# Row-maximum step of the windowed attention layer: one grouped PSUM reduction replaced by fused mask-add-and-max instructions per head

A Trainium2 kernel in raw Bass, reviewed for correctness before it was run.

## The reference

~~~python
import numpy as np
import jax
import jax.numpy as jnp
def _softmax(x, axis=-1):
    return jax.nn.softmax(x, axis=axis)
def _gelu(x):
    return jax.nn.gelu(x, approximate=True)
def _silu(x):
    return jax.nn.silu(x)
def _sigmoid(x):
    return jax.nn.sigmoid(x)
def _layernorm(x, axis=-1, eps=1e-05):
    m = jnp.mean(x, axis=axis, keepdims=True)
    v = jnp.var(x, axis=axis, keepdims=True)
    return (x - m) / jnp.sqrt(v + eps)
def _scatter_add(tgt, idx, src, axis=0):
    return tgt.at[idx].add(src)
def _segment_sum(src, seg, n):
    return jax.ops.segment_sum(src, seg, n)
kernel_name = 'mk_seq_postln_d2_jaxref_r4_ca66f6'
def setup_inputs(seed: int=0):
    np.random.seed(seed)
    _w = jnp.asarray
    def _L0_attn_setup():
        import jax, jax.numpy as jnp
        import numpy as np
        NUM_HEADS = 16
        WINDOW = 128
        def apply_rope(x):
            S, Dh = (x.shape[-2], x.shape[-1])
            half = Dh // 2
            inv_freq = 1.0 / 10000.0 ** (jnp.arange(half, dtype=jnp.float32) / half)
            ang = jnp.arange(S, dtype=jnp.float32)[:, None] * inv_freq[None, :]
            cos, sin = (jnp.cos(ang), jnp.sin(ang))
            x1, x2 = (x[..., :half], x[..., half:])
            return jnp.concatenate([x1 * cos - x2 * sin, x1 * sin + x2 * cos], axis=-1).astype(x.dtype)
        key = jax.random.key(seed)
        ks = jax.random.split(key, 5)
        D = 256
        B, S = (2, 512)
        w = 0.02
        return {'x': jax.random.normal(ks[0], (B, S, D), dtype=jnp.float32), 'Wq': jax.random.normal(ks[1], (D, D), dtype=jnp.float32) * w, 'bq': jnp.zeros((D,), dtype=jnp.float32), 'Wk': jax.random.normal(ks[2], (D, D), dtype=jnp.float32) * w, 'bk': jnp.zeros((D,), dtype=jnp.float32), 'Wv': jax.random.normal(ks[3], (D, D), dtype=jnp.float32) * w, 'bv': jnp.zeros((D,), dtype=jnp.float32), 'Wo': jax.random.normal(ks[4], (D, D), dtype=jnp.float32) * w, 'bo': jnp.zeros((D,), dtype=jnp.float32)}
    _L0_attn_in = _L0_attn_setup()
    def _L0_ffn_setup():
        import jax, jax.numpy as jnp
        import numpy as np
        DM, NE, ES, ESZ = (256, 16, 4, 64)
        BATCH, SEQ = (8, 512)
        key = jax.random.key(seed)
        k = jax.random.split(key, 5)
        scale = 0.02
        return {'x': jax.random.normal(k[0], (BATCH, SEQ, DM), dtype=jnp.float32), 'controller': jax.random.normal(k[1], (DM, NE, ES), dtype=jnp.float32) * scale, 'f1': jax.random.normal(k[2], (DM, NE, ES, ESZ), dtype=jnp.float32) * scale, 'f2': jax.random.normal(k[3], (NE, ES, ESZ, DM), dtype=jnp.float32) * scale, 'bias': jax.random.normal(k[4], (NE, ES, ESZ), dtype=jnp.float32) * scale}
    _L0_ffn_in = _L0_ffn_setup()
    def _L1_attn_setup():
        import jax, jax.numpy as jnp
        import numpy as np
        B, N, C = (4, 1024, 256)
        H = 16
        D = C // H
        EPS = 1e-06
        def _feature_map(x):
            return jax.nn.elu(x) + 1.0
        key = jax.random.key(seed)
        k1, k2, k3, k4 = jax.random.split(key, 4)
        x = jax.random.normal(k1, (B, N, C), dtype=jnp.float32)
        Wqkv = jax.random.normal(k2, (3 * C, C), dtype=jnp.float32) * 0.02
        Wproj = jax.random.normal(k3, (C, C), dtype=jnp.float32) * 0.02
        bproj = jax.random.normal(k4, (C,), dtype=jnp.float32) * 0.02
        return {'x': x, 'Wqkv': Wqkv, 'Wproj': Wproj, 'bproj': bproj}
    _L1_attn_in = _L1_attn_setup()
    def _L1_ffn_setup():
        import jax, jax.numpy as jnp
        import numpy as np
        B, T, D, E, H = (4, 512, 256, 4, 8)
        EPS = 1e-05
        def _uniform(k, shape, bound):
            return jax.random.uniform(k, shape, jnp.float32, -bound, bound)
        def _layernorm(x, w, b):
            mu = jnp.mean(x, axis=-1, keepdims=True)
            var = jnp.mean(jnp.square(x - mu), axis=-1, keepdims=True)
            return (x - mu) * jax.lax.rsqrt(var + EPS) * w + b
        key = jax.random.key(seed)
        ks = jax.random.split(key, 12)
        wb = np.sqrt(6.0 / D) / np.sqrt(6.0)
        wb = 1.0 / np.sqrt(D)
        return {'x': jax.random.normal(ks[0], (B, T, D), jnp.float32), 'router_prob': jax.random.uniform(ks[1], (B, T, E), jnp.float32), 'norm_w': jnp.ones((D,), jnp.float32), 'norm_b': jnp.zeros((D,), jnp.float32), 'q_w': _uniform(ks[2], (D, D), wb), 'q_b': _uniform(ks[3], (D,), wb), 'k_w': _uniform(ks[4], (D, D), wb), 'k_b': _uniform(ks[5], (D,), wb), 'v_w': _uniform(ks[6], (D, D), wb), 'v_b': _uniform(ks[7], (D,), wb), 'o_w': _uniform(ks[8], (D, D), wb), 'o_b': _uniform(ks[9], (D,), wb)}
    _L1_ffn_in = _L1_ffn_setup()
    _d = {'L0_attn_x': _L0_attn_in['x'], 'L0_attn_Wq': _L0_attn_in['Wq'], 'L0_attn_bq': _L0_attn_in['bq'], 'L0_attn_Wk': _L0_attn_in['Wk'], 'L0_attn_bk': _L0_attn_in['bk'], 'L0_attn_Wv': _L0_attn_in['Wv'], 'L0_attn_bv': _L0_attn_in['bv'], 'L0_attn_Wo': _L0_attn_in['Wo'], 'L0_attn_bo': _L0_attn_in['bo'], 'L0_ffn_controller': _L0_ffn_in['controller'], 'L0_ffn_f1': _L0_ffn_in['f1'], 'L0_ffn_f2': _L0_ffn_in['f2'], 'L0_ffn_bias': _L0_ffn_in['bias'], 'L1_attn_Wqkv': _L1_attn_in['Wqkv'], 'L1_attn_Wproj': _L1_attn_in['Wproj'], 'L1_attn_bproj': _L1_attn_in['bproj'], 'L1_ffn_router_prob': _L1_ffn_in['router_prob'], 'L1_ffn_norm_w': _L1_ffn_in['norm_w'], 'L1_ffn_norm_b': _L1_ffn_in['norm_b'], 'L1_ffn_q_w': _L1_ffn_in['q_w'], 'L1_ffn_q_b': _L1_ffn_in['q_b'], 'L1_ffn_k_w': _L1_ffn_in['k_w'], 'L1_ffn_k_b': _L1_ffn_in['k_b'], 'L1_ffn_v_w': _L1_ffn_in['v_w'], 'L1_ffn_v_b': _L1_ffn_in['v_b'], 'L1_ffn_o_w': _L1_ffn_in['o_w'], 'L1_ffn_o_b': _L1_ffn_in['o_b']}
    _x0 = _d['L0_attn_x']
    _d['L0_attn_x'] = jax.random.normal(jax.random.fold_in(jax.random.key(seed), 1), (8, 1024, 256), dtype=_x0.dtype)
    del _x0
    return _d
def reference(L0_attn_x, L0_attn_Wq, L0_attn_bq, L0_attn_Wk, L0_attn_bk, L0_attn_Wv, L0_attn_bv, L0_attn_Wo, L0_attn_bo, L0_ffn_controller, L0_ffn_f1, L0_ffn_f2, L0_ffn_bias, L1_attn_Wqkv, L1_attn_Wproj, L1_attn_bproj, L1_ffn_router_prob, L1_ffn_norm_w, L1_ffn_norm_b, L1_ffn_q_w, L1_ffn_q_b, L1_ffn_k_w, L1_ffn_k_b, L1_ffn_v_w, L1_ffn_v_b, L1_ffn_o_w, L1_ffn_o_b):
    def _L0_attn_ref(x, Wq, bq, Wk, bk, Wv, bv, Wo, bo):
        import jax, jax.numpy as jnp
        import numpy as np
        NUM_HEADS = 16
        WINDOW = 128
        def apply_rope(x):
            S, Dh = (x.shape[-2], x.shape[-1])
            half = Dh // 2
            inv_freq = 1.0 / 10000.0 ** (jnp.arange(half, dtype=jnp.float32) / half)
            ang = jnp.arange(S, dtype=jnp.float32)[:, None] * inv_freq[None, :]
            cos, sin = (jnp.cos(ang), jnp.sin(ang))
            x1, x2 = (x[..., :half], x[..., half:])
            return jnp.concatenate([x1 * cos - x2 * sin, x1 * sin + x2 * cos], axis=-1).astype(x.dtype)
        B, S, D = x.shape
        H = NUM_HEADS
        Dh = D // H
        def proj(W, b):
            y = jnp.einsum('bsd,ed->bse', x, W) + b
            return y.reshape(B, S, H, Dh).transpose(0, 2, 1, 3)
        q = apply_rope(proj(Wq, bq)) * Dh ** (-0.5)
        k = apply_rope(proj(Wk, bk))
        v = proj(Wv, bv)
        scores = jnp.einsum('bhqd,bhkd->bhqk', q, k)
        idx = jnp.arange(S)
        rel = idx[None, :] - idx[:, None]
        blocked = (rel > 0) | (rel < -WINDOW)
        scores = jnp.where(blocked[None, None], -jnp.inf, scores)
        probs = jax.nn.softmax(scores, axis=-1)
        out = jnp.einsum('bhqk,bhkd->bhqd', probs, v)
        out = out.transpose(0, 2, 1, 3).reshape(B, S, D)
        return jnp.einsum('bsd,ed->bse', out, Wo) + bo
    def _L0_ffn_ref(x, controller, f1, f2, bias):
        import jax, jax.numpy as jnp
        import numpy as np
        DM, NE, ES, ESZ = (256, 16, 4, 64)
        BATCH, SEQ = (8, 512)
        ne = controller.shape[1]
        d = x.shape[-1]
        grouped = x.reshape(x.shape[:-2] + (-1, ne, d))
        logits = jnp.einsum('...btd,des->...btes', grouped, controller)
        tie = jnp.linspace(0.0, 1e-06, ne, dtype=logits.dtype).reshape(ne, 1, 1)
        logits = logits + tie
        perm = (logits == jnp.max(logits, axis=-3, keepdims=True)).astype(x.dtype)
        sel = jnp.einsum('...btd,...btes->...besd', grouped, perm)
        inner = jax.nn.relu(jnp.einsum('...besd,desf->...besf', sel, f1) + bias)
        inter = jnp.einsum('...besf,esfd->...besd', inner, f2)
        out = jnp.einsum('...besd,...btes->...btd', inter, perm)
        return out.reshape(x.shape)
    def _L1_attn_ref(x, Wqkv, Wproj, bproj):
        import jax, jax.numpy as jnp
        import numpy as np
        B, N, C = (4, 1024, 256)
        H = 16
        D = C // H
        EPS = 1e-06
        def _feature_map(x):
            return jax.nn.elu(x) + 1.0
        b, n, c = x.shape
        qkv = jnp.einsum('bnc,fc->bnf', x, Wqkv).reshape(b, n, 3, H, D)
        qkv = jnp.transpose(qkv, (2, 0, 3, 1, 4))
        q, k, v = (qkv[0], qkv[1], qkv[2])
        q = _feature_map(q)
        k = _feature_map(k)
        kv = jnp.einsum('bhnd,bhne->bhde', k, v)
        k_sum = k.sum(axis=2)
        z = 1.0 / (jnp.einsum('bhnd,bhd->bhn', q, k_sum)[..., None] + EPS)
        out = jnp.einsum('bhnd,bhde->bhne', q, kv) * z
        out = jnp.transpose(out, (0, 2, 1, 3)).reshape(b, n, c)
        out = jnp.einsum('bnc,oc->bno', out, Wproj) + bproj
        return out
    def _L1_ffn_ref(x, router_prob, norm_w, norm_b, q_w, q_b, k_w, k_b, v_w, v_b, o_w, o_b):
        import jax, jax.numpy as jnp
        import numpy as np
        B, T, D, E, H = (4, 512, 256, 4, 8)
        EPS = 1e-05
        def _uniform(k, shape, bound):
            return jax.random.uniform(k, shape, jnp.float32, -bound, bound)
        def _layernorm(x, w, b):
            mu = jnp.mean(x, axis=-1, keepdims=True)
            var = jnp.mean(jnp.square(x - mu), axis=-1, keepdims=True)
            return (x - mu) * jax.lax.rsqrt(var + EPS) * w + b
        e_cnt = router_prob.shape[2]
        b, t, d = x.shape
        n = t // e_cnt
        h = H
        scale = d ** (-0.5)
        qs, ks_, vs = ([], [], [])
        for e in range(e_cnt):
            xe = x[:, e * n:(e + 1) * n, :]
            xn = _layernorm(xe, norm_w, norm_b)
            m = d // 2 ** e
            xm = xn[..., :m]
            qs.append(jnp.einsum('bnm,dm->bnd', xm, q_w[:, :m]) + q_b)
            ks_.append(jnp.einsum('bnm,dm->bnd', xm, k_w[:, :m]) + k_b)
            vs.append(jnp.einsum('bnm,dm->bnd', xm, v_w[:, :m]) + v_b)
        q = jnp.concatenate(qs, axis=1)
        k = jnp.concatenate(ks_, axis=1)
        v = jnp.concatenate(vs, axis=1)
        dh = d // h
        q = q.reshape(b, t, h, dh).transpose(0, 2, 1, 3)
        k = k.reshape(b, t, h, dh).transpose(0, 2, 1, 3)
        v = v.reshape(b, t, h, dh).transpose(0, 2, 1, 3)
        attn = jnp.einsum('bhqd,bhkd->bhqk', q, k) * scale
        attn = jax.nn.softmax(attn, axis=-1)
        attn_out = jnp.einsum('bhqk,bhkd->bhqd', attn, v)
        attn_out = attn_out.transpose(0, 2, 1, 3).reshape(b, t, d)
        outs = []
        for e in range(e_cnt):
            sl = slice(e * n, (e + 1) * n)
            m = d // 2 ** e
            xm = attn_out[:, sl, :m]
            out = jnp.einsum('bnm,om->bno', xm, o_w[:m, :m]) + o_b[:m]
            pad = d - m
            if pad:
                out = jnp.pad(out, ((0, 0), (0, 0), (0, pad)))
            outs.append(out + x[:, sl, :])
        return jnp.concatenate(outs, axis=1)
    x = L0_attn_x
    x = _layernorm(x + _L0_attn_ref(x, L0_attn_Wq, L0_attn_bq, L0_attn_Wk, L0_attn_bk, L0_attn_Wv, L0_attn_bv, L0_attn_Wo, L0_attn_bo), axis=-1)
    x = _layernorm(x + _L0_ffn_ref(x, L0_ffn_controller, L0_ffn_f1, L0_ffn_f2, L0_ffn_bias), axis=-1)
    x = _layernorm(x + _L1_attn_ref(x, L1_attn_Wqkv, L1_attn_Wproj, L1_attn_bproj), axis=-1)
    x = _layernorm(x + _L1_ffn_ref(x, L1_ffn_router_prob, L1_ffn_norm_w, L1_ffn_norm_b, L1_ffn_q_w, L1_ffn_q_b, L1_ffn_k_w, L1_ffn_k_b, L1_ffn_v_w, L1_ffn_v_b, L1_ffn_o_w, L1_ffn_o_b), axis=-1)
    return x
_drawn_inputs = setup_inputs
def setup_inputs(seed=0):
    import zlib
    import numpy as np
    out = dict(_drawn_inputs(seed))
    spreads = {'L0_attn_bq': (0.0, 0.8),
     'L0_attn_bk': (0.0, 0.8),
     'L0_attn_bv': (0.0, 0.1),
     'L0_attn_bo': (0.0, 0.1),
     'L1_ffn_norm_w': (1.0, 0.6),
     'L1_ffn_norm_b': (0.0, 0.8)}
    factors = {'L0_attn_Wq': 8.0,
     'L0_attn_Wk': 8.0,
     'L0_attn_Wv': 4.611,
     'L0_ffn_bias': 8.0,
     'L1_attn_Wqkv': 4.961,
     'L1_attn_Wproj': 5.053,
     'L1_attn_bproj': 3.096,
     'L1_ffn_q_w': 8.0,
     'L1_ffn_q_b': 8.0,
     'L1_ffn_k_w': 8.0,
     'L1_ffn_k_b': 64.0,
     'L1_ffn_v_w': 6.599,
     'L1_ffn_v_b': 8.0,
     'L1_ffn_o_w': 6.204,
     'L1_ffn_o_b': 15.791}
    for name, (base, spread) in spreads.items():
        noise = np.random.default_rng([zlib.crc32(name.encode()), seed]).standard_normal(out[name].shape)
        drawn = base * np.exp(spread * noise) if base else spread * noise
        out[name] = jnp.asarray(drawn.astype(out[name].dtype))
    for name, factor in factors.items():
        out[name] = (out[name] * factor).astype(out[name].dtype)
    return out
~~~

## The kernel before

This version passed the check below.

Parts that the change does not touch are left out, as marked.

~~~python
import itertools
from contextlib import ExitStack
import concourse.bass as bass
from concourse import mybir
f32 = mybir.dt.float32
f32r = mybir.dt.float32r
bf16 = mybir.dt.bfloat16
ACT = mybir.ActivationFunctionType
ALU = mybir.AluOpType
AX = mybir.AxisListType.X
P = 128
NSEQ, T, D = 8, 1024, 256
NT = T // P
LN_EPS = 1e-5
class Semaphores:
    def __init__(self, nc, ctx):
        self.nc, self.ctx, self.given = nc, ctx, []
        ctx.callback(self.clear)
    def __call__(self, name):
        self.given.append(self.ctx.enter_context(self.nc.semaphore(name)))
        return self.given[-1]
    def clear(self):
# ... lines 23 to 26 left out
def allocators(nc, ctx, semaphores, layer):
    def sb(name, shape, dtype=f32):
        return ctx.enter_context(nc.sbuf_tensor(f"{layer}_{name}", shape, dtype))
    def ps(name, shape, dtype=f32):
        return ctx.enter_context(nc.psum_tensor(f"{layer}_{name}", shape, dtype))
# ... lines 32 to 80 left out
class LayerNorm:
# ... lines 82 to 105 left out
    def reciprocal_root(self, pool, b, use):
        pool.wait_ge(self.aggregated, self.count(b, use) * self.tiles)
        pool.tensor_scalar(self.mv[:, :, 1], self.mv[:, :, 1], LN_EPS, None, ALU.add).then_inc(self.var_ready, 1)
        pool.wait_ge(self.var_ready, self.count(b, use))
        pool.tensor_tensor(self.rstd[:, :], self.mv[:, :, 1], self.half[:, :], ALU.pow).then_inc(self.rstd_ready, 1)
# ... lines 111 to 123 left out
class Opening:
    def __init__(self, sb, sem):
        self.ident = sb("ident", [P, P]); self.xn = sb("xn", [P, NT, D]); self.xT = sb("xT", [P, T]); self.ones = sb("ones", [P, 32])
        self.setup = sem("setup"); self.ident_loaded = sem("ident_loaded"); self.x_loaded = Signal(sem("x_loaded"), 1, 16)
        self.ln = LayerNorm(sb, sem, "first", self.setup, 1)
        self.shift = sb("shift", [P, NT]); self.shifted = [sem("scaled"), sem("shift_ready")]
    def memsets(self, dve):
# ... lines 131 to 150 left out
class Schedule:
# ... lines 152 to 176 left out
            for signal, count in self.reader(was[1:]):
                signal.wait(pe, X - step[0] + i // size + was[0], count)
        return self.slot(step, X)
    def left(self):
        n, size, slots = len(self.slots), len(self.plan), {}
        for B in range(-self.offsets[-1], self.blocks - self.offsets[0]):
            for i, step in enumerate(self.plan):
                if 0 <= B + step[0] < self.blocks:
                    slots[(B * size + i) % n] = [(s.sem, s.count(B + step[0], count)) for s, count in self.reader(step[1:])]
        return [slots[i] for i in range(n)]
    def put(self, step, instruction):
        self.filled[step[0]].by(instruction)
    def loop(self, eng, piece):
        def body(B):
            for step in self.steps:
                if 0 <= B + step[0] < self.blocks:
                    piece(step, B + step[0], (B + step[0]) // 2, B % 2 ^ step[0] % 2, B)
        reach = [s[0] for s in self.steps]
        for B in range(-max(reach), self.blocks - min(reach)):
            body(B)
def window_attention_layer(nc, block, semaphores, x_in, y_out, wq_in, wk_in, bq_in, bk_in, wvT, bv_in, woT, bo_in, cos_in, sin_in,
                           mask_in, maskT_in, ident_in, ident16_in, scratch):
    H, DH = 16, 16
    BT = 4
    BW = BT * P
    HG = 4
    NHG = H // HG
    HR = DH // 2
    NBLOCK = NSEQ * NT // BT
    NP = H // 2
    ROWS = 3 * DH
    HALF = P // 2
    SCALE = float(DH) ** -0.5
    CH = D // P
    begun = {1: [(2, "split q", 0)], 2: [(2, "split k", 0)], 3: [(2, "stack k", 0)]}
    front = {0: [(-1, "aoT", 1), (2, "xT", 0), (2, "xT", 1), (2, "q", 0)],
             1: [(2, "k", 0), (0, "again", 0)],
             2: [(0, "bias", 0), (-1, "proj", 0), (-1, "statistics", 0)],
             3: [(-1, "normalise", 0), (0, "aoT", 0), (1, "v", 0)]}
    steps = [(3, "load", 0)]
    for i in range(BT):
        on, tn = divmod(i + 3, BT)
        ot, tt = divmod(i + 1, BT)
        steps += merged([(0, "pv", NHG * i + g) for g in range(NHG)], [(on, "nat", NHG * tn + g) for g in range(NHG)],
                        begun.get(i, []))
        steps += [(0, "oT", i)]
        steps += merged([(ot, "tr", NHG * tt + g) for g in range(NHG)], [(on, "maxT", tn), (on, "place", tn), (0, "back", i)], front[i])
        if i == 2:
            steps += [(2, "stack q", 0)]
    slotted = ("xT", "q", "k", "v", "nat", "maxT", "tr", "back", "aoT", "proj")
    with ExitStack() as ctx:
        sb, ps, sem = allocators(nc, ctx, semaphores, "l0a")
        consts = sem("consts"); setup = sem("setup")
        ident = sb("ident", [P, P]); ident16 = sb("ident16", [P, P], bf16)
        mask = sb("mask", [P, 2, P], bf16)
        maskT = sb("maskT", [P, 2, P], bf16)
        wq = sb("wq", [P, CH, D]); wk = sb("wk", [P, CH, D]); wv = sb("wv", [P, CH, D]); wo = sb("wo", [P, CH, D])
        bq = sb("bq", [P, 2]); bk = sb("bk", [P, 2]); bv = sb("bv", [P, D]); bo = sb("bo", [P, D])
        cos = sb("cos", [P, T]); sin = sb("sin", [P, T])
        x = sb("x", [P, 2, BT, D])
        total = sb("total", [P, 2, BT, D])
        xT = sb("xT", [P, 2, CH, BW])
        turned = sb("turned", [P, 4, BW])
        rot = turned[:, 0::2, :]
        as_given = [turned[:, w, :].rearrange("p (c n) -> p c n", c=CH) for w in range(2)]
        hi = sb("hi", [P, 2, 2, BW], f32r); lo = sb("lo", [P, 2, 2, BW], f32r)
        Qs = sb("Qs", [P, NP, T], f32r)
        Ks = sb("Ks", [P, NP, T], f32r)
        V = sb("V", [P, NT, H, 2 * DH])
        probs = sb("probs", [P, 2, H, 2, P])
        oT = sb("oT", [P, 4, P])
        recip = sb("recip", [P, BT, H])
        ao = sb("ao", [P, BT, D]); aoT = sb("aoT", [P, CH, BW])
        rowmax = sb("rowmax", [P, BT, 2, NP])
        maxT = sb("maxT", [H, 2, P], f32r)
        ln = LayerNorm(sb, sem, "ln", setup, 1, BT)
        schedule = Schedule(steps, slotted, [ps(f"slot{i}", [P, 1024]) for i in range(3)], NBLOCK)
        arrived = schedule.arrived
        O = [ps(f"O{i}", [P, 4, P]) for i in range(2)]
        def signal(name, per, step=1):
            return Signal(sem(name), per, step)
        x_loaded = [signal(f"x_loaded{i}", 1, 16) for i in range(2)]
        x_again = signal("x_again", 1, 16); stored = signal("stored", 1, 16)
        filled = {o: signal(f"filled{o - schedule.offsets[0]}", sum(s[0] == o for s in schedule.plan))
                  for o in schedule.offsets}
        xT_ready = signal("xT_ready", CH); biased = signal("biased", 1)
        turned_ready = signal("turned_ready", 8); rot_ready = signal("rot_ready", 4)
        hi_ready = signal("hi_ready", 2); lo_ready = signal("lo_ready", 2)
        v_ready = signal("v_ready", 1)
        bounced = {w: signal(f"bounced_{w}", 2, 16) for w in "qk"}
        stacked = {w: signal(f"stacked_{w}", 6, 16) for w in "qk"}
        max_ready = signal("max_ready", BT * NHG); maxT_ready = signal("maxT_ready", BT)
        placed = [signal(f"placed{t}", BT, 16) for t in range(2)]
        exp_ready = signal("exp_ready", BT * NHG); pv_done = signal("pv_done", BT * NHG)
        oT_ready = signal("oT_ready", BT); recip_ready = signal("recip_ready", BT); ao_ready = signal("ao_ready", BT)
        aoT_ready = signal("aoT_ready", 2); summed = signal("summed", 1)
        def reader(name):
            kind, n = name
            return [{"nat": (max_ready, n + 1), "maxT": (maxT_ready, n + 1), "tr": (exp_ready, n + 1),
                    "back": (ao_ready, n + 1), "aoT": (aoT_ready, n + 1), "proj": (summed, 1),
                    "xT": (xT_ready, n + 1), "q": (turned_ready, 4), "k": (turned_ready, 8), "v": (v_ready, 1)}[kind]]
        schedule.signals(filled, reader)
        NCONST = 12 + 2 * HR
        NSETUP = 8
        def by_pair(slot):
            return slot[:, :].rearrange("p (s j a q) -> p s j a q", s=2, j=2, a=2)
        @block.sync
        def _(sp):
            x_loaded[0].by(sp.dma_start(x[:, 0, :, :], tokens(x_in, 0)[:, 0:BT, :]))
            for dst, src in ((ident, ident_in), (ident16, ident16_in), (cos, cos_in), (sin, sin_in)):
                sp.dma_start(dst[:, :], src).then_inc(consts, 16)
            for dst, src in ((mask, mask_in), (maskT, maskT_in)):
                sp.dma_start(dst[:, :, :], src.rearrange("p (a n) -> p a n", a=2)).then_inc(consts, 16)
            for dst, src in ((as_given[0], wq_in), (as_given[1], wk_in), (wv[:, :, :], wvT), (wo[:, :, :], woT)):
                sp.dma_start(dst, src.rearrange("(c p) n -> p c n", p=P)).then_inc(consts, 16)
            for dst, src in ((bv, bv_in), (bo, bo_in)):
                sp.dma_start(dst[:, :], on_all_partitions(src, D)).then_inc(consts, 16)
            for s in (*x_loaded, x_again, stored, *bounced.values(), *stacked.values()):
                s.start(sp)
            sp.wait_ge(setup, NSETUP)
            def piece(step, X, seq, n, B):
                _, kind, i = step
                def block_of(dram):
                    return tokens(dram, seq)[:, BT * n:BT * n + BT, :]
                if kind == "load" and X:
                    xT_ready.wait(sp, X - 2)
                    alone(sp)
                    x_loaded[n].by(sp.dma_start(x[:, n, :, :], block_of(x_in)))
                if kind == "again":
                    stored.wait(sp, X - 2)
                    alone(sp)
                    x_again.by(sp.dma_start(total[:, n, :, :], block_of(x_in)))
                if kind in ("split q", "split k"):
                    w = kind[-1]
                    i = "qk".index(w)
                    stacked[w].wait(sp, X - 2)
                    alone(sp)
                    lo_ready.wait(sp, X, i + 1)
                    for part, source in enumerate((hi, lo)):
                        bounced[w].by(sp.dma_start(scratch[i, part, n].rearrange("(r d) s j t -> (d s j) r t", r=2),
                                                   words(source[:, i, :, :])))
                if kind in ("stack q", "stack k"):
                    w = kind[-1]
                    i = "qk".index(w)
                    exp_ready.wait(sp, X - 2)
                    alone(sp)
                    bounced[w].wait(sp, X)
                    for s in range(2):
                        for term, part in enumerate((0, 1, 0) if w == "q" else (0, 0, 1)):
                            first = HALF * s + term
                            dst = (Qs, Ks)[i][first:first + ROWS - 2:3, :, BW * n:BW * n + BW]
                            stacked[w].by(sp.dma_start(words(dst), scratch[i, part, n, :, s, :, :]))
                if kind == "normalise":
# ... lines 330 to 334 left out
        def _(pool):
# ... lines 336 to 342 left out
            def piece(step, X, seq, n, B):
                _, kind, i = step
                if kind == "bias":
                    x_again.wait(pool, X)
                    biased.by(pool.tensor_tensor(total[:, n, :, :], total[:, n, :, :], each_tile(bo, BT), ALU.add))
                if kind in ("q", "k"):
                    i = "qk".index(kind)
                    turned_ready.wait(pool, X, 4 * i + 2)
                    rot_ready.by(pool.tensor_tensor(rot[:, 0, :], turned[:, 0, :], turned[:, 1, :], ALU.subtract))
                    turned_ready.wait(pool, X, 4 * i + 4)
                    rot_ready.by(pool.tensor_tensor(rot[:, 1, :], turned[:, 2, :], turned[:, 3, :], ALU.add))
                if kind in ("split q", "split k"):
                    i = "qk".index(kind[-1])
# ... lines 356 to 364 left out
            for s in (xT_ready, hi_ready, exp_ready, oT_ready, aoT_ready, *placed):
                s.start(act)
            for dst, src in ((bq, bq_in), (bk, bk_in)):
                for d in range(HR):
                    act.dma_start(dst[H * d:H * d + H, :], src.rearrange("(j s d) r -> d s j r", s=2, d=HR)[d, :, :, :])\
                        .then_inc(consts, 16)
            act.wait_ge(setup, NSETUP)
            act.wait_ge(consts, 16 * NCONST)
            def piece(step, X, seq, n, B):
                _, kind, i = step
                if kind == "xT":
                    xT_ready.by(act.copy(xT[:, n, i, :], arrived(act, X, step)[:, 0:BW]))
                if kind in ("split q", "split k"):
                    i = "qk".index(kind[-1])
                    bounced["qk"[i]].wait(act, X - 1)
                    rot_ready.wait(act, X, 2 * i + 2)
                    hi_ready.by(act.copy(hi[:, i, :, :], rot[:, :, :]))
                if kind == "tr":
                    t, g = i // NHG, i % NHG
                    s = by_pair(arrived(act, X, step)).rearrange("p s j a q -> p (s j) a q")
                    pv_done.wait(act, X if t else X - 1, NHG * ((t - 1) % BT) + g + 1)
                    reach = 1 if n and t == BT - 1 else 2
                    exp_ready.by(act.activation(probs[:, t % 2, HG * g:HG * g + HG, 0:reach, :], s[:, :, 0:reach, :],
                                                ACT.Exp, scale=SCALE))
                if kind == "place":
                    maxT_ready.wait(act, X, i + 1)
                    tok = BW * n + P * i
                    for s in range(2):
                        placed[i % 2].by(act.dma_start(words(Qs[HALF * s + ROWS:HALF * s + ROWS + 1, :, tok:tok + P]),
                                                       words(maxT[NP * s:NP * s + NP, i % 2, :])))
                if kind == "oT":
                    pv_done.wait(act, X, NHG * i + NHG)
                    schedule.wait_filled(act, X if i else X - 1, ("back", (i - 1) % BT))
                    oT_ready.by(act.copy(oT[:, :, :], O[i % 2][:, :, :]))
                if kind == "aoT":
                    s = arrived(act, X, step)[:, 0:2 * CH * P].rearrange("p (c n) -> p c n", c=CH)
                    aoT_ready.by(act.copy(aoT[:, :, 2 * P * i:2 * P * i + 2 * P], s))
            schedule.loop(act, piece)
        @block.vector
        def _(dve):
            dve.memset(V[:, :, :, :], 1.0).then_inc(setup, 1)
            dve.memset(ln.half[:, :], -0.5).then_inc(setup, 1)
            for s in (turned_ready, v_ready, max_ready, maxT_ready, recip_ready, ao_ready, summed):
                s.start(dve)
            dve.wait_ge(consts, 16 * NCONST)
            for w, given in zip((wq, wk), as_given):
                for s in range(2):
                    to = w[:, :, :].rearrange("p c (r d s j) -> p (c r) d s j", r=2, d=HR, s=2)[:, :, :, s, :]
                    dve.tensor_copy(to, given.rearrange("p c (r j s d) -> p (c r) d s j", r=2, s=2, d=HR)[:, :, :, s, :])\
                        .then_inc(setup, 1)
            dve.wait_ge(setup, NSETUP)
            def piece(step, X, seq, n, B):
                _, kind, i = step
                cols = slice(BW * n, BW * n + BW)
                if kind in ("q", "k"):
                    i = "qk".index(kind)
                    bias = (bq, bk)[i]
                    s = arrived(dve, X, step)
                    hi_ready.wait(dve, X if i else X - 1, 1 if i else 2)
                    lo_ready.wait(dve, X if i else X - 1, 1 if i else 2)
                    for j, (r, table) in enumerate(((0, cos), (1, sin), (0, sin), (1, cos))):
                        turned_ready.by(dve.scalar_tensor_tensor(turned[:, j, :], s[:, BW * r:BW * r + BW],
                                                                 bias[:, r:r + 1], table[:, cols], ALU.add, ALU.mult))
                if kind == "v":
                    s = arrived(dve, X, step)
                    pv_done.wait(dve, X - 1, NHG)
                    for t in range(BT):
                        last = dve.tensor_tensor(V[:, BT * n + t, :, 0:DH],
                                                 s[:, D * t:D * t + D].rearrange("p (h d) -> p h d", h=H),
                                                 bv[:, :].rearrange("p (h d) -> p h d", h=H), ALU.add)
                    v_ready.by(last)
                if kind == "nat":
                    t, g = i // NHG, i % NHG
                    s = arrived(dve, X, step)[:, :].rearrange("p (s j k) -> p s j k", s=2, j=2)
                    first = 0 if n or t else P
                    max_ready.by(dve.reduce_max(rowmax[:, t, :, 2 * g:2 * g + 2], s[:, :, :, first:2 * P], AX))
                if kind == "maxT":
                    s = arrived(dve, X, step)
                    placed[i % 2].wait(dve, X - (i < 2), ((i - 2) % BT // 2 + 1) * 2)
                    maxT_ready.by(dve.tensor_copy(maxT[:, i % 2, :], s[0:H, 0:P]))
                if kind == "back":
                    s = arrived(dve, X, step)[:, 0:512].rearrange("p (h d) -> p h d", h=H)
                    recip_ready.by(dve.reciprocal(recip[:, i, :], s[:, :, DH]))
                    recip_ready.wait(dve, X, i + 1)
                    ao_ready.by(dve.tensor_tensor(ao[:, i, :].rearrange("p (h d) -> p h d", h=H), s[:, :, 0:DH],
                                                  recip[:, i, :].unsqueeze(2).broadcast_to([P, H, DH]), ALU.mult))
                if kind == "proj":
                    s = arrived(dve, X, step)
                    biased.wait(dve, X)
                    summed.by(dve.tensor_tensor(total[:, n, :, :], s[:, :].rearrange("p (t n) -> p t n", t=BT),
                                                total[:, n, :, :], ALU.add))
                if kind == "statistics":
                    summed.wait(dve, X)
                    ln.statistics(dve, total[:, n, :, :], X, 0)
                if kind == "normalise":
                    ln.normalise(dve, total[:, n, :, :], total[:, n, :, :], X, 0)
            schedule.loop(dve, piece)
        @block.tensor
        def _(pe):
            mm = nc.tensor.matmul
            for s in (*filled.values(), pv_done):
                s.start(pe)
            pe.wait_ge(setup, NSETUP)
            pe.wait_ge(consts, 16 * NCONST)
            def piece(step, X, seq, n, B):
                _, kind, i = step
                t, g = i // NHG, i % NHG
                tile = BT * n + t
                if kind == "pv":
                    exp_ready.wait(pe, X, i + 1)
                    if i == 0:
                        v_ready.wait(pe, X)
                    if g == 0:
                        oT_ready.wait(pe, X if t >= 2 else X - 1, (t - 2) % BT + 1)
                    back = 1 if tile else 0
                    for a in range(back, -1, -1):
                        for j in range(HG):
                            last = mm(O[t % 2][32 * j:32 * j + 32, g, :], V[:, tile - a, HG * g + j, :],
                                      probs[:, (t - a) % 2, HG * g + 2 * (j % 2) + j // 2, a, :],
                                      start=a == back, stop=a == 0, tile_position=(0, 32 * j))
                    pv_done.by(last)
                if kind not in slotted:
                    return
                if kind == "xT":
                    x_loaded[n].wait(pe, X // 2)
                if kind == "q":
                    xT_ready.wait(pe, X)
                if kind == "nat" and i == 0:
                    stacked["q"].wait(pe, X)
                    stacked["k"].wait(pe, X)
                if kind == "maxT":
                    max_ready.wait(pe, X, NHG * i + NHG)
                if kind == "tr" and g == 0:
                    placed[t % 2].wait(pe, X, 2 * (t // 2 + 1))
                    if t < BT - 1:
                        placed[(t + 1) % 2].wait(pe, X, 2 * ((t + 1) // 2 + 1))
                    elif n == 0:
                        placed[0].wait(pe, X + 1, 2)
                if kind == "back":
                    oT_ready.wait(pe, X, i + 1)
                if kind == "aoT":
                    ao_ready.wait(pe, X, 2 * i + 2)
                if kind == "proj":
                    aoT_ready.wait(pe, X)
                s = schedule.use(pe, X, step, B)
                if kind == "xT":
                    for tt in range(BT):
                        last = nc.tensor.transpose(s[:, P * tt:P * tt + P], x[:, n, tt, P * i:P * i + P], ident[:, :])
                if kind in ("q", "k"):
                    w = wq if kind == "q" else wk
                    for r in range(2):
# ... lines 516 to 523 left out
                if kind in ("nat", "tr"):
                    o = by_pair(s)
                    here = slice(P * tile, P * tile + P)
                    if kind == "nat":
                        reach = slice(0 if tile else 1, 2)
                        rows, table, left, right = ROWS, mask, Qs, Ks
                        moving = slice(P * (tile - 1 + reach.start), P * tile + P)
                    else:
# ... lines 532 to 552 left out
                if kind == "maxT":
                    last = nc.tensor.transpose(s[0:H, 0:P], rowmax[:, i, :, :].rearrange("p s j -> p (s j)"), ident[:, :])
                if kind == "back":
                    for gg in range(NHG):
# ... lines 557 to 569 left out
def token_choice_layer(nc, block, semaphores, x_in, y_out, controller, f1_in, f2_in, f1_bias, tie_in, ident_in, scratch):
    G = 16
    E, F = 64, 64
    EH = E // 2
    TT = 2 * NT
    NG = TT * P // G
    J = P // EH
    NQ = NG // J
    CH = D // P
    TP = TT // 2
    PAIRS = EH // 2
    HB = 8
    IN = PAIRS // 2
    NC = TT // 4
    NB = NSEQ // 2
# ... lines 585 to 607 left out
    with ExitStack() as ctx:
# ... lines 609 to 654 left out
        NCONST = 3
        NSETUP = 3
# ... lines 657 to 788 left out
        def _(dve):
# ... lines 790 to 794 left out
            def mark(X, half):
                marks, top = choice[:, half, :, :], best[:, half, :]
                rated.wait(dve, X, half + 1)
                best_ready.by(dve.reduce_max(top, marks, AX))
                best_ready.wait(dve, X, half + 1)
                choice_ready.by(dve.tensor_tensor(marks, marks, top.unsqueeze(2).broadcast_to([P, NQ, G]), ALU.is_equal))
            def piece(step, X, seq, n, B):
# ... lines 802 to 804 left out
                if kind == "logits":
# ... lines 806 to 808 left out
                    for half in range(2):
                        spread_ready[half].wait(dve, X - 1)
                        alone(dve)
                        rated.by(dve.tensor_tensor(choice[:, half, :, :], s[:, half, :, :],
                                                   tie[:, :].unsqueeze(1).broadcast_to([P, NQ, G]), ALU.add))
                    mark(X, 0)
                if kind == "second":
# ... lines 816 to 828 left out
                if kind == "h":
                    s = arrived(dve, X, step)
                    for n in range(HB):
                        p = HB * i + n
                        hidden_free(dve, X, p)
                        hidden_odd.by(dve.tensor_scalar(hidden[64:128, p % 8, :], s[64:128, NG * n:NG * n + NG],
                                                        b1[64:128, p:p + 1], 0.0, ALU.add, ALU.max))
                if kind == "inter":
                    s = arrived(dve, X, step)
                    e = 4 * (i % IN)
                    inter_odd.by(dve.tensor_copy(wide[:, e + 1:e + 4:2, :], s[:, 512:1024].rearrange("p (e d) -> p e d", e=2)))
                if kind == "out":
# ... lines 841 to 846 left out
                    if i >= NC:
                        summed.wait(dve, X, i - NC + 1)
                    summed.by(dve.tensor_tensor(part, s, part, ALU.add))
                    if i >= NC:
                        summed.wait(dve, X, i + 1)
# ... lines 852 to 941 left out
def linear_attention_layer(nc, block, semaphores, tail, opening, x_in, y_out, wqkvT, wprojT, bproj, ident_in, head_blocks_in):
    DH = 16
    HC = P // DH
    CH = D // P
    EPS = 1e-6
    W1 = P + HC
    PAIRS = NT // 2
    plan = [("xT", c) for c in range(CH)] + [("q", c) for c in range(CH)] + [("kv", g) for g in range(PAIRS)]
    plan += ["state"] + [("mix", g) for g in range(PAIRS)] + [("aoT", c) for c in range(CH)] + [("proj", g) for g in range(2)]
    with ExitStack() as ctx:
# ... lines 952 to 999 left out
        NCONST = 4
# ... lines 1001 to 1018 left out
        def _(pool):
# ... lines 1020 to 1022 left out
            def bias_x(st, b):
                pool.wait_ge(st.x_loaded, 16 * b + 16)
                pool.wait_ge(st.features, b * (CH + PAIRS) + 1)
                pool.tensor_tensor(st.sum[:, :, :], st.x[:, :, :], each_tile(bias), ALU.add).then_inc(st.biased, 1)
            def norm(st, b):
                st.ln.reciprocal_root(pool, b, 0)
# ... lines 1029 to 1074 left out
        def _(dve):
# ... lines 1076 to 1080 left out
            def feature(st, b, i, out, x, e):
                dve.wait_ge(st.exp_ready, b * (CH + PAIRS) + i + 1)
                dve.scalar_tensor_tensor(out, x, 0.0, e, ALU.max, ALU.add).then_inc(st.features, 1)
            def features_q(st, b):
                for c in range(CH):
# ... lines 1086 to 1097 left out
            def mix(st, b):
                for g in range(PAIRS):
                    s = arrived(dve, st, b, ("mix", g))[:, :].rearrange("p (t n) -> p t n", t=2)[:, :, 0:CH * W1]\
                        .rearrange("p t (c n) -> p t c n", c=CH)
                    z = st.z[:, g, :, :, :]
                    dve.tensor_scalar(z, s[:, :, :, P:W1], EPS, None, ALU.add).then_inc(st.den_ready, 1)
                    dve.wait_ge(st.den_ready, PAIRS * b + g + 1)
                    dve.reciprocal(z, z).then_inc(st.z_ready, 1)
# ... lines 1106 to 1112 left out
            def residual(st, b):
                for g in range(2):
                    s = arrived(dve, st, b, ("proj", g))[:, :].rearrange("p (t n) -> p t n", t=4)
                    dve.wait_ge(st.biased, b + 1)
                    part = st.sum[:, 4 * g:4 * g + 4, :]
                    dve.tensor_tensor(part, s, part, ALU.add).then_inc(st.summed, 1)
                dve.wait_ge(st.summed, 2 * b + 4)
                st.ln.statistics(dve, st.sum, b, 0)
# ... lines 1121 to 1210 left out
def nested_width_attention_layer(nc, block, semaphores, tail, opening, x_in, y_out, q_wT, q_b, k_wT, k_b, v_wT, v_b, o_wT, o_b, norm_w, norm_b, scratch):
    H, DH = 8, 32
    NE = 4
    QW = T // NE
    SCALE = float(D) ** -0.5
    width = [D >> e for e in range(NE)]
    BATCHES = [[(h, 0) for h in range(4)], [(h, 0) for h in range(4, 8)], [(h, 1) for h in range(4)],
               [(0, 2), (1, 2), (0, 3)]]
    UNITS = [u for batch in BATCHES for u in batch]
    FIRST = [sum(len(b) for b in BATCHES[:i]) for i in range(len(BATCHES))]
    NU, NB = len(UNITS), len(BATCHES)
    NSTAGE = 2 * NB
    HKT, SKT = NT // 2, NT // 4
    TR = [(FIRST[i] + u, half) for i in range(NB) for half in range(2) for u in range(len(BATCHES[i]))]
    OF_UNIT = [i for i in range(NB) for _ in BATCHES[i]]
    USED = {(c, "k"): T for c in range(2)} | {(0, "q"): T, (1, "q"): QW}
    PROJECTIONS = [("k", 0), ("q", 0), ("k", 1), ("q", 1)]
# ... lines 1228 to 1237 left out
    for s in range(NSTAGE):
# ... lines 1239 to 1248 left out
        if half:
            row = [step for at in row for step in ([at, (0, "add", FIRST[i] + at[2] - tr[0][2])] if at in tr else [at])]
            row[4:4] = [(placing[0], "place", placing[1])]
            for h in range(2):
# ... lines 1253 to 1260 left out
    with ExitStack() as ctx:
# ... lines 1262 to 1269 left out
        hi = sb("hi", [P, T], f32r); lo = sb("lo", [P, T], f32r)
        rowmax = sb("rowmax", [P, 2 * NU])
        maxT = sb("maxT", [8, 2, P], f32r)
        own_ln = LayerNorm(sb, sem, "own", opening.setup, 1)
# ... lines 1274 to 1277 left out
        V = sb("V", [P, 2, NT, D])
# ... lines 1279 to 1285 left out
        OS = [ps(f"os{i}", [P, 2, QW]) for i in range(2)]
        SHIFT_ROW = 3 * DH
# ... lines 1288 to 1311 left out
        NFIRST, NCONST = 6, 4
# ... lines 1313 to 1369 left out
        def _(pool):
# ... lines 1371 to 1379 left out
            def piece(step, X, seq, n, B):
# ... lines 1381 to 1384 left out
                if kind == "double":
                    pool.wait_ge(consts, 16 * NCONST)
                    x_again.wait(pool, X)
                    pool.tensor_tensor(total[:, :, :], total[:, :, :], total[:, :, :], ALU.add).then_inc(doubled, 1)
                    pool.wait_ge(doubled, X + 1)
                    for e in range(NE):
                        part = total[:, 2 * e:2 * e + 2, 0:width[e]]
                        x2_ready.by(pool.tensor_tensor(part, part, ob[:, 0:width[e]].unsqueeze(1).broadcast_to([P, 2, width[e]]), ALU.add))
                if kind == "add" and not at_end(X, OF_UNIT[i]):
                    b = OF_UNIT[i]
                    u = i - FIRST[b]
                    exp_done.wait(pool, X, TR.index((i, 1)) + 1)
                    sum_done.wait(pool, X if b else X - 1, b if b else NB)
                    halved.by(pool.tensor_tensor(added[:, u, :], probs[:, 0, u, :], probs[:, 1, u, :], ALU.add))
                    halved.wait(pool, X, i + 1)
                    add_done.by(pool.tensor_tensor(added[:, u, 0:SKT * QW], added[:, u, 0:SKT * QW], added[:, u, SKT * QW:HKT * QW], ALU.add))
                if kind == "root":
                    own_ln.reciprocal_root(pool, X, 0)
# ... lines 1403 to 1464 left out
        def _(dve):
# ... lines 1466 to 1478 left out
            def piece(step, X, seq, n, B):
# ... lines 1480 to 1486 left out
                if step[1:] == ("xT", 2):
                    s = arrived(dve, X, step)
                    v_ready.wait(dve, X - 1)
                    xT_ready[2].by(dve.tensor_scalar(xT[1][:, :], s[:, 0:QW], nw[:, 1:2], nb[:, 1:2], ALU.mult, ALU.add))
                if kind in ("k", "q"):
                    used = USED[(i, kind)]
# ... lines 1493 to 1497 left out
                    lo_ready.by(dve.scalar_tensor_tensor(lo[:, 0:used], s[:, 0:used], bias[:, i:i + 1],
                                                         hi[:, 0:used], ALU.add, ALU.subtract))
                if kind == "v":
                    s = arrived(dve, X, step)
                    if X == 0:
                        dve.wait_ge(consts, 16 * NCONST)
                    v_ready.by(dve.tensor_tensor(V[:, X % 2, 4 * i:4 * i + 4, :],
                                                 s[:, :].rearrange("p (t n) -> p t n", t=4), each_tile(vb, 4), ALU.add))
                if kind == "nat":
                    s = arrived(dve, X, step)
                    max_done.by(dve.reduce_max(rowmax[:, i:i + 1], s[:, :], AX))
                if kind == "mT":
                    units = 2 * len(BATCHES[i])
# ... lines 1511 to 1515 left out
                if step[1:] == ("out", 0):
                    s = arrived(dve, X, step)
                    x2_ready.wait(dve, X)
                    summed.by(dve.tensor_tensor(total[:, 0:2, :], s[:, 0:2 * D].rearrange("p (t n) -> p t n", t=2),
                                                total[:, 0:2, :], ALU.add))
                if step[1:] == ("out", 1):
                    s = arrived(dve, X, step)
                    col = 0
                    for e in range(1, NE):
                        w = width[e]
                        o = s[:, col:col + 2 * w].rearrange("p (t n) -> p t n", t=2)
                        col += 2 * w
                        summed.by(dve.tensor_tensor(total[:, 2 * e:2 * e + 2, 0:w], o, total[:, 2 * e:2 * e + 2, 0:w], ALU.add))
                if kind == "finish":
                    if i == 0:
# ... lines 1531 to 1536 left out
        def _(pe):
# ... lines 1538 to 1544 left out
            def piece(step, X, seq, n, B):
# ... lines 1546 to 1603 left out
                if kind == "xT":
                    first, tiles, c = ((0, 4, 0), (4, 4, 0), (0, 2, 1))[i]
                    for t in range(tiles):
                        last = nc.tensor.transpose(s[:, P * t:P * t + P], xn[:, first + t, P * c:P * c + P], ident[:, :])
                if kind in ("k", "q"):
                    w = wk if kind == "k" else wq
# ... lines 1610 to 1627 left out
                if kind == "mT":
                    cols = slice(2 * FIRST[i], 2 * FIRST[i] + 2 * len(BATCHES[i]))
                    last = nc.tensor.transpose(s[0:cols.stop - cols.start, 0:P], rowmax[:, cols], ident[:, :])
                if kind == "tr":
                    u, half = TR[i]
# ... lines 1633 to 1648 left out
def four_layers(nc, x, wq, wk, bq, bk, wv, bv, wo, bo, cos, sin, mask, maskT, ident, ident16,
                controller, f1, f2, f1_bias, tie, wqkv, wproj, bproj, head_blocks,
                q_w, q_b, k_w, k_b, v_w, v_b, o_w, o_b, norm_w, norm_b, out):
    def dram(name, shape):
        return nc.dram_tensor(name, shape, f32, kind="Internal").ap()
    x1, x2, x3 = (dram(f"x{i}", (NSEQ, T, D)) for i in (1, 2, 3))
    with ExitStack() as counting:
        semaphores = Semaphores(nc, counting)
        with nc.Block() as block:
            window_attention_layer(nc, block, semaphores, x, x1, wq, wk, bq, bk, wv, bv, wo, bo, cos, sin, mask, maskT, ident, ident16,
                                   dram("qk_rows", (2, 2, 2, 16, 2, 8, T // 2)))
    with ExitStack() as counting, ExitStack() as kept:
# ... lines 1661 to 1669 left out
def shape_constants():
# ... lines 1671 to 1681 left out
    return {
        "cos": np.ascontiguousarray(np.repeat(np.cos(ang).astype(np.float32).T, 16, axis=0)),
        "sin": np.ascontiguousarray(np.repeat(np.sin(ang).astype(np.float32).T, 16, axis=0)),
        "mask": np.concatenate([before(i[None, :], i[:, None]), own(i[None, :], i[:, None])], 1).astype(bf),
        "maskT": np.concatenate([own(i[:, None], i[None, :]), before(i[:, None], i[None, :])], 1).astype(bf),
        "ident": np.eye(P, dtype=np.float32), "ident16": np.eye(P, dtype=np.float32).astype(bf),
        "tie": np.linspace(0.0, 1e-6, 16, dtype=np.float32), "heads": heads,
    }
def kernel(**inputs):
# ... lines 1691 to 1698 left out
    args = [
        a["L0_attn_x"], a["L0_attn_Wq"][order].T, a["L0_attn_Wk"][order].T, column(a["L0_attn_bq"][order]),
        column(a["L0_attn_bk"][order]), a["L0_attn_Wv"].T, a["L0_attn_bv"], a["L0_attn_Wo"].T, a["L0_attn_bo"],
        c["cos"], c["sin"], c["mask"], c["maskT"], c["ident"], c["ident16"],
        a["L0_ffn_controller"].reshape(D, 64), a["L0_ffn_f1"].reshape(D, 64, 64), a["L0_ffn_f2"].reshape(64, 64, D),
        column(a["L0_ffn_bias"]), c["tie"],
# ... lines 1705 to 1710 left out
    for i, v in enumerate(args):
        v = np.ascontiguousarray(v)
        arrays[f"in_{i}_dram"] = v
        aps.append(nc.dram_tensor(f"in_{i}_dram", v.shape, mybir.dt.from_np(v.dtype), kind="ExternalInput").ap())
    out = nc.dram_tensor("out_dram", (NSEQ, T, D), f32, kind="ExternalOutput").ap()
# ... lines 1716 to 1719 left out
~~~

## The change

The window attention layer needs, for each query and head, the largest masked score, used as the softmax shift. The change computes it on VectorE with a fused elementwise add and max reduction. For each of the four head slices in a score slot, it adds the resident bf16 mask to the PSUM scores, discards the elementwise result into a scratch tile and writes the maximum straight into its `rowmax` column. The signal to the consumers still fires once per group, on the last of the four instructions.

~~~diff
--- before.py
+++ after.py
@@ -248,8 +248,9 @@
         recip = sb("recip", [P, BT, H])
         ao = sb("ao", [P, BT, D]); aoT = sb("aoT", [P, CH, BW])
         rowmax = sb("rowmax", [P, BT, 2, NP])
         maxT = sb("maxT", [H, 2, P], f32r)
+        junk = sb("junk", [P, 2 * P])
         ln = LayerNorm(sb, sem, "ln", setup, 1, BT)
         schedule = Schedule(steps, slotted, [ps(f"slot{i}", [P, 1024]) for i in range(3)], NBLOCK)
         arrived = schedule.arrived
         O = [ps(f"O{i}", [P, 4, P]) for i in range(2)]
@@ -436,9 +437,13 @@
                 if kind == "nat":
                     t, g = i // NHG, i % NHG
                     s = arrived(dve, X, step)[:, :].rearrange("p (s j k) -> p s j k", s=2, j=2)
                     first = 0 if n or t else P
-                    max_ready.by(dve.reduce_max(rowmax[:, t, :, 2 * g:2 * g + 2], s[:, :, :, first:2 * P], AX))
+                    for h in range(2):
+                        for j in range(2):
+                            last = dve.tensor_tensor_reduce(junk[:, first:2 * P], s[:, h, j, first:2 * P], mask[:, :, :].rearrange("p a n -> p (a n)")[:, first:2 * P],
+                                                     1.0, -3e38, ALU.add, ALU.max, rowmax[:, t, h, 2 * g + j:2 * g + j + 1])
+                    max_ready.by(last)
                 if kind == "maxT":
                     s = arrived(dve, X, step)
                     placed[i % 2].wait(dve, X - (i < 2), ((i - 2) % BT // 2 + 1) * 2)
                     maxT_ready.by(dve.tensor_copy(maxT[:, i % 2, :], s[0:H, 0:P]))
~~~

## The check

The check is the build for the chip, then a run in the instruction-level simulator with its race detector on. The run must end, and the outputs must be finite and agree with the reference within bounds. The ways it can end:

A. it passes
B. a data race: two accesses to the same memory (SBUF, PSUM or DRAM) that nothing orders, a PSUM bank conflict among them
C. a semaphore race: a wait that different increments can meet, or an increment or clear that is not ordered with a wait and can change what the wait sees
D. deadlock or hang: instructions wait on each other for ever, whether the build finds the cycle, the simulator stops, or the run times out
E. NaN or inf turns up in an output or on the way
F. wrong values: finite, but they differ from the reference by more than the check allows
G. a read of memory that was never written or still holds another tile's data, or an access out of bounds
H. the build refuses the kernel: no space, an operand or instruction that the hardware rules do not allow, or a check of the builder such as low-precision accumulation
I. the chip stops the program with an error

## The review, before the run

**Layout and indices.** The old reduction took `s[:, :, :, first:2 * P]` and wrote `rowmax[:, t, :, 2 * g:2 * g + 2]`. The new loops read `s[:, h, j, first:2 * P]` and write column `2 * g + j` of half `h`. These are the same four maxima in the same four places. The loops reuse neither `i`, `n`, `t` nor `g`.

**Mask alignment.** `mask` is `[before | own]`, query on the partition and key on the free axis. The slot's last axis is `(a q)`, with the previous tile first, so flattening `p a n -> p (a n)` matches the 256 score columns. Tile 0 has `first = P`. The matmul then writes only `reach = slice(1, 2)`, and both operands are cut at `P`, so no unwritten PSUM column is read.

**Numerics.** The PE still uses `mask` as its `nat` table, so blocked entries probably receive the mask twice. Allowed entries should gain 0, and the diagonal is always allowed, so the maximum is unchanged. The initial value -3e38 lies below any real score. A mask constant near the bf16 limit would overflow to -inf in `junk` only, and nothing reads `junk`. The constant is in lines not shown.

**Signal counts.** `max_ready` has `per = BT * NHG = 16`. There is still exactly one `max_ready.by(last)` per `nat` step, 16 per block. The PE waits `NHG * i + NHG` before `maxT`, and slot reuse waits `n + 1`. Both are unchanged.

**Only the last instruction signals.** The first three reads of the slot and writes of `rowmax` are covered only by in-order completion on VectorE. The existing `v` step relies on the same thing: four `tensor_tensor` instructions, then `v_ready.by(last)`. That version passed, so the idiom holds.

**`rowmax` reuse.** The next block overwrites the columns after the PE's `maxT` transpose has read them. That chain still runs through `filled` and the slots.

**Mask load.** VectorE waits `consts, 16 * NCONST` before the schedule starts, which covers the mask DMA.

**`junk`.** This place deserves the least trust. All four instructions of a step, and every later `nat` step, write the same bytes `junk[:, first:2 * P]`, and no wait stands between consecutive ones of one step. There is no reader, so only write-after-write remains, on one in-order engine and the same lanes. The Trainium skill's VectorE page ("VectorE: DVE Perf Modes") reports stale data for same-engine read-after-write, which is why `recip_ready.wait(dve, X, i + 1)` exists. It reports no such fault for two writes. A detector that demands a semaphore for any same-engine overlap would flag this at once, and no shown line proves that it tolerates it. Every same-engine hazard visible elsewhere on VectorE happens to be ordered by a wait.

**Operand rules.** One tensor input is in PSUM and the other in SBUF. The Trainium skill's PSUM page allows at most one PSUM input to a VectorE instruction, so this is legal. `junk` and `rowmax` are fp32 in SBUF. The inputs mix fp32 and bf16. `tensor_tensor_reduce` appears nowhere else in the shown code, so its argument order `(…, 1.0, -3e38, ALU.add, ALU.max, accumulator)` and its acceptance by the build are unproven here. That is the second doubt.

**Space.** The listed tiles come to about 195,856 bytes per partition plus a small LayerNorm share. Adding 1,024 gives about 197 KB, or 192.4 KiB. This passes 192 KiB but stays under the roughly 208 KiB that the Trainium skill's SBUF page gives as usable on trn2.

**Deadlock.** No wait was added or removed, so no new cycle can appear. Four instructions cost more VectorE time, but nothing checked depends on that.

The remaining risks are the scratch writes and the build's view of the fused instruction. In-order writes with no reader are benign on this engine, so passing is the likeliest single result.

A 0.49, B 0.25, C 0.01, D 0.01, E 0.02, F 0.04, G 0.01, H 0.16, I 0.01

Forecast: A

## The result

The version failed with a data race.

~~~text
RaceCondition: Single-core race (core 0)
WRITE(l0a_junk) without proper synchronization with prior op WRITE(l0a_junk) which is DVE instruction #19, but this WRITE is only synchronized with DVE instructions through #14.
Prior Instruction I-2467 : DVE TENSOR_TENSOR_REDUCE_ADD_MAX wait:S[l0a_filled2]>=41 out=[dt.float32@l0a_junk_set+128:[[256, 128], [1, 128]], dt.float32@l0a_rowmax_set:[[64, 128], [1, 1]]] in=[dt.float32@l0a_slot2_set+128:[[1024, 128], [1, 128]], dt.bfloat16@l0a_mask_set+128:[[256, 128], [1, 128]], -300000000000000000000000000000000000000, 1] isa_opcode=174 verify=True op_name=TENSOR_TENSOR_REDUCE_ADD_MAX rd1_en=True subdim=0 shape=CustomDveShape.TTSS imm2=0.0 row=1 perf_max=0 stateful=False 
Current Instruction I-2468 : DVE TENSOR_TENSOR_REDUCE_ADD_MAX out=[dt.float32@l0a_junk_set+128:[[256, 128], [1, 128]], dt.float32@l0a_rowmax_set+1:[[64, 128], [1, 1]]] in=[dt.float32@l0a_slot2_set+384:[[1024, 128], [1, 128]], dt.bfloat16@l0a_mask_set+128:[[256, 128], [1, 128]], -300000000000000000000000000000000000000, 1] isa_opcode=174 verify=True op_name=TENSOR_TENSOR_REDUCE_ADD_MAX rd1_en=True subdim=0 shape=CustomDveShape.TTSS imm2=0.0 row=1 perf_max=0 stateful=False 
~~~

## The repair

A later version passed the same check. Against the failing version:

~~~diff
--- before.py
+++ after.py
@@ -243,19 +243,18 @@
         Qs = sb("Qs", [P, NP, T], f32r)
         Ks = sb("Ks", [P, NP, T], f32r)
         V = sb("V", [P, NT, H, 2 * DH])
         probs = sb("probs", [P, 2, H, 2, P])
         oT = sb("oT", [P, 4, P])
         recip = sb("recip", [P, BT, H])
         ao = sb("ao", [P, BT, D]); aoT = sb("aoT", [P, CH, BW])
         rowmax = sb("rowmax", [P, BT, 2, NP])
         maxT = sb("maxT", [H, 2, P], f32r)
-        junk = sb("junk", [P, 2 * P])
         ln = LayerNorm(sb, sem, "ln", setup, 1, BT)
         schedule = Schedule(steps, slotted, [ps(f"slot{i}", [P, 1024]) for i in range(3)], NBLOCK)
         arrived = schedule.arrived
         O = [ps(f"O{i}", [P, 4, P]) for i in range(2)]
         def signal(name, per, step=1):
             return Signal(sem(name), per, step)
         x_loaded = [signal(f"x_loaded{i}", 1, 16) for i in range(2)]
         x_again = signal("x_again", 1, 16); stored = signal("stored", 1, 16)
         filled = {o: signal(f"filled{o - schedule.offsets[0]}", sum(s[0] == o for s in schedule.plan))
@@ -434,19 +433,19 @@
                                                  s[:, D * t:D * t + D].rearrange("p (h d) -> p h d", h=H),
                                                  bv[:, :].rearrange("p (h d) -> p h d", h=H), ALU.add)
                     v_ready.by(last)
                 if kind == "nat":
                     t, g = i // NHG, i % NHG
                     s = arrived(dve, X, step)[:, :].rearrange("p (s j k) -> p s j k", s=2, j=2)
                     first = 0 if n or t else P
                     for h in range(2):
                         for j in range(2):
-                            last = dve.tensor_tensor_reduce(junk[:, first:2 * P], s[:, h, j, first:2 * P], mask[:, :, :].rearrange("p a n -> p (a n)")[:, first:2 * P],
+                            last = dve.tensor_tensor_reduce(s[:, h, j, first:2 * P], s[:, h, j, first:2 * P], mask[:, :, :].rearrange("p a n -> p (a n)")[:, first:2 * P],
                                                      1.0, -3e38, ALU.add, ALU.max, rowmax[:, t, h, 2 * g + j:2 * g + j + 1])
                     max_ready.by(last)
                 if kind == "maxT":
                     s = arrived(dve, X, step)
                     placed[i % 2].wait(dve, X - (i < 2), ((i - 2) % BT // 2 + 1) * 2)
                     maxT_ready.by(dve.tensor_copy(maxT[:, i % 2, :], s[0:H, 0:P]))
                 if kind == "back":
                     s = arrived(dve, X, step)[:, 0:512].rearrange("p (h d) -> p h d", h=H)
                     recip_ready.by(dve.reciprocal(recip[:, i, :], s[:, :, DH]))
~~~

## Which parts matter

Each of these was run through the same check:

- only the part of the repair at lines 443 to 443 (from `last = dve.tensor_tensor_reduce(junk[:, first:2 * P], s[:, h, j, first`) of the failing version: passed the check

## Why

**The fault.** The change adds one scratch tile, `junk = sb("junk", [P, 2 * P])`, and makes four fused instructions per `nat` step write it. The output operand is `junk[:, first:2 * P]`. It depends on neither `h` nor `j`, so all four write the same columns.

Only `max_ready.by(last)` raises a semaphore, and it does so on the fourth. The first three raise nothing, so no wait could be placed on them. Between consecutive instructions there is no wait either.

**The message.** Both instructions write `l0a_junk_set+128` for 128 columns, so `first` is `P`, which means `n` and `t` are both 0. The `rowmax` outputs are at +0 and +1, and the slot inputs at +128 and +384. The slot view has 256 columns per (h, j), so these are (0, 0) and (0, 1) of group `g = 0`. They are the first and second instructions of one `nat` step.

The prior instruction carries `wait:S[l0a_filled2]>=41`; the current one carries no wait at all. It is therefore ordered only after VectorE work that an earlier wait had confirmed, which the tool gives as #14. The overlapping write is #19.

The number fits the shown code. Before the first `nat` step VectorE issues 2 memsets, 4 weight copies and three groups of 4 rotary products (`q` and `k` of block 0, `q` of block 1). That makes 18, so the first fused instruction would be #19 if the tool counts only these and starts at one.

The overlap is not limited to this pair. The same bytes are written again by the third and fourth instructions and by every later `nat` step. The tool reports only the first.

**What in the version is sound.** The four instructions read different slot columns and write different `rowmax` columns. The `v` step has the same form, with one signal on the last of four writes. Its writes go to different tiles, `V[:, BT * n + t, :, 0:DH]`, so the four writes of one step do not overlap.

**The repair.** Line 443 now sends the elementwise output to `s[:, h, j, first:2 * P]`, the columns the instruction reads. The four outputs start at slot columns 0, 256, 512 and 768 (plus `first`) and are disjoint.

Reuse across steps follows the slot protocol. PE refills a slot through `schedule.use`, which waits for the previous step's reader. For `nat` that is `max_ready` at `n + 1`. VectorE then waits in `arrived`. The discarded sums thus gain an order that already existed.

The run of line 443 alone passed, so that line is the whole repair. Deleting the `junk` declaration only frees 1,024 bytes per partition. The overlap itself is gone, so this is a real removal of the unordered access and does not merely silence the report.

**Other ways.** A semaphore on each fused instruction with a wait before the next, across steps too, should also order the writes; not run. Four separate scratch slices would end the overlap inside a step, but the next `nat` step would write them again. Waiting for its own slot does not by itself confirm the step just before; not run.

**Not settled.** The bodies of `Signal`, `Schedule` and `merged` are partly left out, so the instruction count above is a consistent reading and not a proof.

## On a chip

Probably only the checker objects: no line reads `junk`, so whichever write lands last, `rowmax` is unaffected. This rests on the code; the VectorE page of the Trainium skill measures stale same-engine read-after-write and says that the pipeline drain does not make it safe, but nothing shown measures two overlapping writes.

## The review in hindsight

The review found the right bytes and the right hazard: under `junk` it said that every `nat` instruction writes the same columns, with no wait between consecutive ones of one step, and it named this the place of least trust. It then chose A, with B at 0.25.

The step that went wrong is "In-order writes with no reader are benign on this engine, so passing is the likeliest single result." That answers whether values suffer. The check asks whether two accesses are ordered, and a dead buffer is no exemption.

Tolerance of same-engine overlap was left open, although the review itself noted that "Every same-engine hazard visible elsewhere on VectorE happens to be ordered by a wait." That was the evidence to weigh: `recip_ready.wait(dve, X, i + 1)` and `best_ready.wait(dve, X, half + 1)` order VectorE against itself, and on the Pool engine `halved.wait(pool, X, i + 1)` does the same. These three guard a read after a write, so they suggested a strict rule for `junk` without proving it.

The `v` step was sound support for the slot reads and the `rowmax` columns. It gave no support for `junk`, since its four writes go to different `V` tiles.

The arguments on layout, counts and operand rules hold; the repaired version keeps the same fused instruction and passed.

## What to carry to other kernels

When a fused instruction must write an elementwise result that nobody wants, treat that scratch output as a full write: list every instruction that writes the same bytes and find the wait between each pair, even on one engine. The race detector here flagged write after write on VectorE with no reader involved. On VectorE, a signal on the last instruction of a group orders nothing inside the group, so check that no member touches bytes that another member writes unless a wait or an explicit drain orders the two. Sending the discarded result over the instruction's own input, where that buffer is already handed back by a semaphore, passed here; it destroys that input, so check that nothing reads it afterwards.
